# Low-resolution multi-head attention followed by grouped spatial and spectral gating

A Trainium2 kernel in raw Bass, and a series of changes to it. Each change is traced through the code, then its result is given.

The kernel first walks 16 images of eight 128-channel tiles each, pooling, normalising and running eight attention heads at 16 by 16 resolution, and then walks 128 full-size tiles, to each of which an upsampled low-resolution result is added before it is gated and stored. SP moves data, Pool takes partial sums, ACT does squares and table functions, DVE does elementwise work and reductions, and PE writes eight PSUM banks that serve several purposes in turn. Each engine runs its own instruction stream with its own `Fori` loops. Streams are joined by `Steps` semaphores: each named step adds 1, and `after` waits for `i * len(self.names) + self.names.index(name) + 1`. DMA completions add 16 each, and `landed` waits for whole multiples of 16.

## The inputs

The reference program's inputs, by name, type and shape:

~~~text
x: float32 [16, 1024, 64, 64]
L0_conv_w_qkv: float32 [768, 1024]
L0_conv_temperature: float32 [8, 1, 1]
L0_conv_w_proj: float32 [1024, 256]
L0_conv_bn_gamma: float32 [1024]
L0_conv_bn_beta: float32 [1024]
L1_conv_w1: float32 [32, 32]
L1_conv_b1: float32 [32]
L1_conv_gn_gamma: float32 [32]
L1_conv_gn_beta: float32 [32]
L1_conv_w_dw: float32 [32, 1, 3, 3]
L1_conv_b_dw: float32 [32]
L1_conv_w_pw: float32 [32, 32]
L1_conv_b_pw: float32 [32]
L1_conv_w_fp: float32 [32, 32]
L1_conv_b_fp: float32 [32]
~~~

## The kernel

This version passes the check below. Parts that the changes do not touch are left out, as marked.

~~~python
import math
from contextlib import ExitStack
import numpy as np
import concourse.bass as bass
from concourse import mybir
F32 = mybir.dt.float32
BF16 = mybir.dt.bfloat16
ALU = mybir.AluOpType
ACT = mybir.ActivationFunctionType
AX = mybir.AxisListType
B, CH, H, W = 16, 1024, 64, 64
PIX = H * W
P = 128
TPB = CH // P
NT = B * TPB
GC = 32
NG = P // GC
HEADS, DPH = 8, 32
TD = HEADS * DPH
PH = PW = 16
LOW = PH * PW
EPS = 1e-5
KW = W // 2 + 1
HH = H // 2
ROW3 = 3 * PH
def constants():
# ... lines 27 to 88 left out
    c["group_cols"] = np.tile(np.kron(np.eye(NG), np.ones((GC, 1))), (1, HH))
    c["chan_sel"] = np.tile(np.eye(GC), (NG, 1))
    return {"c_" + n: np.ascontiguousarray(a, dtype=np.float32) for n, a in c.items()}
TAP_FILLS = [(0, 12), (12, 12), (24, 8)]
SHIFT_PLAN = [(kh * 3 + kw, d) for kh in range(3) for kw in range(3) for d in (-1, 0, 1)
              if any(0 <= ho + (kh - 1) - 2 * d < 2 for ho in range(2))]
class Steps:
    def __init__(self, sem, names):
        self.sem, self.names, self.pos = sem, names, 0
    def done(self, name):
        assert self.names[self.pos] == name, (self.names[self.pos], name)
        self.pos = (self.pos + 1) % len(self.names)
        return self.sem
    def at(self, i, name):
        return i * len(self.names) + self.names.index(name) + 1
def after(eng, steps, i, name):
    if isinstance(i, int) and i < 0:
        return
    eng.wait_ge(steps.sem, steps.at(i, name))
def landed(eng, sem, n):
    if isinstance(n, int) and n <= 0:
        return
    eng.wait_ge(sem, n * 16)
def build(nc, a, out):
# ... lines 113 to 115 left out
    low3 = nc.dram_tensor("low3", [NT, 3, 18 * PW, P], BF16, kind="Internal").ap()
    turn = nc.dram_tensor("turn", [2, P, PIX], F32, kind="Internal").ap()
    with ctx:
        def sb(name, cols, dt=F32, parts=P):
            return ctx.enter_context(nc.sbuf_tensor(name, [parts, cols], dt))
        def sem(name):
            return ctx.enter_context(nc.semaphore(name))
        def steps(name, names):
            return Steps(sem(name), names)
        bank = [ctx.enter_context(nc.psum_tensor(f"bank{k}", [P, 512], F32)) for k in range(8)]
# ... lines 126 to 152 left out
        ARENA = 46000
        arena = sb("arena", ARENA)
        at = [0]
        def carve(cols, dt=F32, parts=P):
            n = cols if dt == F32 else cols // 2
            v = arena[0:parts, at[0]:at[0] + n]
            at[0] += n
            assert at[0] <= ARENA, at[0]
            return v if dt == F32 else v.bitcast(BF16)
        XR = 4
# ... lines 163 to 193 left out
        X = [carve(PIX) for _ in range(2)]
        YS = [carve(17 * P, BF16, 96).rearrange("p (i c) -> p i c", i=17) for _ in range(2)]
        GT = carve(PIX)
        G2 = carve(PIX)
        AH = carve(PIX)
        MAG = carve(2048)
        SQ = [carve(512) for _ in range(2)]
        SIG = [carve(1024) for _ in range(4)]
        TR = carve(2048)
        JUNK = carve(PIX, BF16)
        TP = carve(9 * NG * 34).rearrange("p (t h g) -> p t h g", t=9, g=NG)
        TG = carve(NG * HH)
        ROWS = carve(PIX, F32, 8)
        RC = carve(P)
        CATS = [carve(P) for _ in range(2)]
        FRL = carve(GC)
        EDGE = carve(6)
        SHW = [carve(P) for _ in range(2)]
        PAR = [carve(32) for _ in range(2)]
        SM = carve(64)
        FR = carve(32)
        ALG = carve(NG)
        SQN = carve(64)
        NYM = carve(64)
        FM = carve(64)
        MAP = carve(2 * P).rearrange("p (m x) -> p m x", m=2)
# ... lines 220 to 251 left out
        XL = [sem(f"tile_slot{k}_landed") for k in range(2)]
        YL = [sem(f"low_slot{k}_landed") for k in range(2)]
# ... lines 254 to 280 left out
        N_CONST = len(consts) + 7 + 6
        @block.sync
        def _(sp):
            for dst, name in consts:
                sp.dma_start(dst[:, :], a[name]).then_inc(cst, 16)
            for k, name in enumerate(["b1", "gn_gamma", "gn_beta", "b_dw", "b_pw", "b_fp"]):
                sp.dma_start(colw[:, k:k + 1], a[name]).then_inc(cst, 16)
            sp.dma_start(wdw[:, :], a["w_dw"]).then_inc(cst, 16)
            sp.dma_start(gram, a["c_up_gram"].rearrange("p (k l) -> p k l", k=2)).then_inc(cst, 16)
            sp.dma_start(wp, a["w_proj_t"].rearrange("(o p) c -> p o c", p=P)).then_inc(cst, 16)
            sp.dma_start(wq, a["w_qkv_t"].rearrange("(t p) o -> p t o", p=P)).then_inc(cst, 16)
            sp.dma_start(tempc, a["temperature"]).then_inc(cst, 16)
            sp.dma_start(beta_row[:, :], a["beta_row"]).then_inc(cst, 16)
            sp.dma_start(cw[:, 0:32], a["w_fp"]).then_inc(cst, 16)
            sp.wait_ge(zeroed, 1)
            for g in range(NG):
# ... lines 297 to 300 left out
            def load1(b, s):
                n = b * TPB + s - XR
                after(sp, asq, n, "sq")
                after(sp, vpool, n, "pool")
                sp.dma_start(xr[s % XR], x_tiles[b * TPB + s]).then_inc(xl[s % XR], 16)
# ... lines 306 to 338 left out
            def turn2(i, u):
                after(sp, vf, i, "gx")
                sp.dma_start(turn[u], X[u]).then_inc(turned, 16)
                landed(sp, turned, i + 1)
                after(sp, ps, i - 1, "h7")
                for j in range(2):
                    sp.dma_start(G2[64 * j:64 * j + 64, :].rearrange("h (c w) -> h c w", c=64),
                                 turn[u, 64 * j:64 * j + 64, :].rearrange("c (h w) -> h c w", h=64)).then_inc(g2l, 16)
            def rows2(i):
                after(sp, vb, i, "fmap")
                after(sp, pb, i - 1, "arg7")
                for m in range(2):
                    for g in range(NG):
                        r = NG * m + g
                        sp.dma_start(ROWS[r:r + 1, :].rearrange("r (h x) -> r h x", h=HH),
                                     MAP[g::NG, m, :]).then_inc(mapl, 16)
            def store2(i, u):
                for q in range(4):
                    after(sp, ab, i, f"mean{q}")
                    sp.dma_start(out_tiles[i][:, q * 1024:(q + 1) * 1024], SIG[q]).then_inc(stored[q], 16)
            def step(pr, u, load=True):
                i = 2 * pr + u
                if load:
                    load2(pr + u, 1 - u)
                turn2(i, u)
                rows2(i)
                store2(i, u)
            load2(0, 0)
            step(0, 0)
            step(0, 1)
            with sp.Fori(1, NT // 2 - 1) as pr:
                step(pr, 0)
                step(pr, 1)
            step(NT // 2 - 1, 0)
            step(NT // 2 - 1, 1, load=False)
            for q in range(4):
                landed(sp, stored[q], NT)
        @block.gpsimd
        def _(pool):
            pool.memset(w1bd[:, :], 0.0)
            pool.memset(wpbd[:, :], 0.0)
            pool.memset(wptbd[:, :], 0.0).then_inc(zeroed, 1)
            pool.dma_start(upmat[:, :], a["c_upsample"]).then_inc(upl, 16)
            landed(pool, lows[0], 6 * B)
            landed(pool, lows[1], 6 * B)
            after(pool, vlow, B - 1, "lo1")
            after(pool, plow, B - 1, "y1")
            pool.memset(TP, 0.0).then_inc(pads, 1)
            def front(i, u):
                after(pool, vf, i, "add7")
                after(pool, vf, i - 1, "cat")
                pool.tensor_tensor(TR[:, 0:2048], X[u][:, 0:2048], X[u][:, 2048:4096],
                                   op=ALU.add).then_inc(gf.done("col0"), 1)
                n = 1024
                for k in range(1, 6):
                    after(pool, gf, i, f"col{k - 1}")
                    dst = RC[:, 64:128] if n == 64 else TR[:, 0:n]
                    pool.tensor_tensor(dst, TR[:, 0:n], TR[:, n:2 * n], op=ALU.add).then_inc(gf.done(f"col{k}"), 1)
                    n //= 2
            front(0, 0)
            front(1, 1)
            with pool.Fori(1, NT // 2) as pr:
                front(2 * pr, 0)
                front(2 * pr + 1, 1)
        @block.scalar
        def _(act):
            after(act, vset, 0, "max")
            act.activation(beta_row[:, :], beta_row[:, :], ACT.Exp, bias=cw[:, 33:34],
                           accum_out=cw[:, 40:41]).then_inc(aset.done("exprow"), 1)
            act.activation(cw[:, 41:42], colw[:, BETA:BETA + 1], ACT.Exp, bias=cw[:, 33:34]).then_inc(aset.done("expcol"), 1)
            def square1(b, s):
                landed(act, xl[s % XR], 2 * b + s // XR + 1)
                if s == 0:
                    after(act, pstat, b - 1, "stats")
                after(act, asq, b * TPB + s - 1, "sq")
                act.activation(junk1, xr[s % XR], ACT.Square, accum_out=st[:, TPB + s:TPB + s + 1]).then_inc(asq.done("sq"), 1)
            def image1(b):
                after(act, vstat, b, "var")
                act.activation(gn[:, 24:32], gn[:, 16:24], ACT.Sqrt).then_inc(astat.done("std"), 1)
                after(act, vqkv, b, "copy")
                act.activation(qk2, qk, ACT.Square).then_inc(aqkv.done("sq"), 1)
                after(act, pqkv, b, "norms")
                act.activation(qk2[:, 0:2, :], bank[4][:, :].rearrange("p (o l) -> p o l", o=2), ACT.Sqrt)
                act.activation(qk2[:, 2:4, :], bank[5][:, :].rearrange("p (o l) -> p o l", o=2),
                               ACT.Sqrt).then_inc(aqkv.done("norm"), 1)
            def head1(n):
                after(act, vhead, n, "max")
                for l in range(2):
                    act.activation(prob[:, l, :], bank[6][:, l * LOW:(l + 1) * LOW], ACT.Exp, bias=hc[:, l:l + 1],
                                   accum_out=hc[:, 2 + l:3 + l]).then_inc(ahead.done(f"exp{l}"), 1)
            for s in range(TPB):
                square1(0, s)
            image1(0)
            def image_step(b):
                for s in range(TPB):
                    square1(b, s)
                    head1((b - 1) * TPB + s)
                image1(b)
            image_step(1)
            with act.Fori(2, B) as b:
                image_step(b)
            for s in range(TPB):
                head1((B - 1) * TPB + s)
            after(act, vmid, 0, "eps")
            act.activation(bvar, bvar, ACT.Sqrt).then_inc(amid.done("std"), 1)
            def front(i, u):
                after(act, vf, i, "add7")
                after(act, pf, i - 1, "stats")
                after(act, am, i - 1, "sq")
                act.activation(JUNK, X[u], ACT.Square, accum_out=PAR[u][:, 1:2]).then_inc(af.done("sq"), 1)
                after(act, vf, i, "var")
                act.activation(PAR[u][:, 5:6], PAR[u][:, 4:5], ACT.Sqrt).then_inc(af.done("std"), 1)
            def gate(i, u):
                after(act, pm, i, "w1")
                act.activation(SHW[u], bank[7][:, 128:256], ACT.Sigmoid, bias=colw[:, B1:B1 + 1]).then_inc(am.done("sig"), 1)
            def gate_stats(i, u):
                after(act, vm, i, "gated")
                after(act, af, i, "sq")
                act.activation(JUNK, GT, ACT.Square, accum_out=SM[:, 1:2]).then_inc(am.done("sq"), 1)
                after(act, vm, i, "gvar")
                act.activation(SM[:, 5:6], SM[:, 4:5], ACT.Sqrt).then_inc(am.done("std"), 1)
                after(act, vm, i, "max")
                act.activation(FR, bank[7][:, 320:352], ACT.Exp, bias=SM[:, 10:11],
                               accum_out=SM[:, 11:12]).then_inc(am.done("exprow"), 1)
                act.activation(SM[:, 12:13], SM[:, 9:10], ACT.Exp, bias=SM[:, 10:11]).then_inc(am.done("expcol"), 1)
            def taps2(i):
                for k, (c0, n) in enumerate(TAP_FILLS):
                    after(act, pt, i, f"t{k}")
                    if k == 0:
                        after(act, pb, i - 1, "wmap")
                    act.activation(TP[:, :, 1 + c0:1 + c0 + n, :],
                                   bank[4 + k % 2][:, 0:36 * n].rearrange("p (c t g) -> p t c g", t=9, g=NG),
                                   ACT.Copy).then_inc(at_.done(f"t{k}"), 1)
            def spectrum(i):
                for k in range(8):
# ... lines 474 to 491 left out
            def back(i, u):
                for q in range(8):
                    after(act, pb, i, f"arg{q}")
                    if q % 2 == 0:
                        landed(act, stored[q // 2], i)
                    act.activation(SIG[q // 2][:, (q % 2) * 512:(q % 2 + 1) * 512], bank[q % 2][:, :], ACT.Sigmoid,
                                   bias=colw[:, BFP:BFP + 1]).then_inc(ab.done(f"sig{q}"), 1)
                for q in range(4):
                    after(act, vb, i, f"mul{q}")
                    act.activation(SIG[q], SIG[q], ACT.Identity, bias=PAR[u][:, 2:3]).then_inc(ab.done(f"mean{q}"), 1)
            def step(i, u):
                front(i, u)
                gate(i, u)
                taps2(i)
                gate_stats(i, u)
                spectrum(i)
                back(i, u)
            step(0, 0)
            step(1, 1)
            with act.Fori(1, NT // 2) as pr:
                step(2 * pr, 0)
                step(2 * pr + 1, 1)
        @block.vector
        def _(dve):
            landed(dve, cst, N_CONST)
            dve.memset(cov, 0.0).then_inc(vmid0.done("zero"), 1)
            dve.tensor_reduce(cw[:, 32:33], cw[:, 0:32], axis=AX.X, op=ALU.add).then_inc(vset.done("wfp"), 1)
# ... lines 519 to 542 left out
            def pool1(b, s):
                landed(dve, xl[s % XR], 2 * b + s // XR + 1)
                dve.tensor_reduce(pooled[0][:, s, :].rearrange("p (r c) -> p r c", r=PH),
                                  xr[s % XR].rearrange("p (r a c e) -> p r c a e", r=PH, a=4, c=PW),
                                  axis=AX.XY, op=ALU.add).then_inc(vpool.done("pool"), 1)
                after(dve, vpool, b * TPB + s, "pool")
                if s == 0:
                    after(dve, pstat, b - 1, "stats")
                dve.tensor_reduce(st[:, s:s + 1], pooled[0][:, s, :], axis=AX.X, op=ALU.add).then_inc(vpool.done("sum"), 1)
            def image1(b):
                after(dve, pstat, b, "stats")
                n = 1.0 / (GC * PIX)
                dve.tensor_scalar(gn[:, 0:8], bank[0][:, 0:8], n, None, ALU.mult).then_inc(vstat.done("mean"), 1)
                after(dve, vstat, b, "mean")
                dve.tensor_tensor(gn[:, 8:16], gn[:, 0:8], gn[:, 0:8], op=ALU.mult).then_inc(vstat.done("msq"), 1)
                after(dve, vstat, b, "msq")
                dve.scalar_tensor_tensor(gn[:, 16:24], bank[0][:, 8:16], n, gn[:, 8:16], op0=ALU.mult,
                                         op1=ALU.subtract).then_inc(vstat.done("var0"), 1)
                after(dve, vstat, b, "var0")
                dve.tensor_scalar(gn[:, 16:24], gn[:, 16:24], EPS, None, ALU.add).then_inc(vstat.done("var"), 1)
                after(dve, astat, b, "std")
                dve.reciprocal(gn[:, 32:40], gn[:, 24:32]).then_inc(vstat.done("rstd"), 1)
                after(dve, vstat, b, "rstd")
                dve.tensor_scalar(gn[:, 40:48], gn[:, 32:40], 1.0 / 16, None, ALU.mult).then_inc(vstat.done("r16"), 1)
                dve.scalar_tensor_tensor(gn[:, 48:56], gn[:, 0:8], -1.0, gn[:, 32:40], op0=ALU.mult,
                                         op1=ALU.mult).then_inc(vstat.done("shift"), 1)
                after(dve, vstat, b, "shift")
                after(dve, pqkv, b - 1, "v")
                for t in range(TPB):
                    dve.tensor_scalar(xn[:, t, :], pooled[0][:, t, :], gn[:, 40 + t:41 + t], gn[:, 48 + t:49 + t],
                                      ALU.mult, ALU.add).then_inc(vstat.done(f"xn{t}"), 1)
                after(dve, pqkv, b, "qk")
                dve.tensor_copy(qk[:, 0:2, :], bank[1][:, :].rearrange("p (o l) -> p o l", o=2))
                dve.tensor_copy(qk[:, 2:4, :], bank[2][:, :].rearrange("p (o l) -> p o l", o=2)).then_inc(vqkv.done("copy"), 1)
                after(dve, pqkv, b, "v")
                dve.tensor_copy(vt, bank[3][:, :].rearrange("p (m d) -> p m d", m=2)).then_inc(vqkv.done("v"), 1)
                after(dve, aqkv, b, "norm")
                dve.tensor_scalar(qk2, qk2, 1e-12, None, ALU.max).then_inc(vqkv.done("floor"), 1)
                after(dve, vqkv, b, "floor")
                dve.reciprocal(qk2, qk2).then_inc(vqkv.done("recip"), 1)
                after(dve, vqkv, b, "recip")
                for o in range(2):
                    ins = dve.scalar_tensor_tensor(qk[:, o, :], qk[:, o, :], tempc[:, o:o + 1], qk2[:, o, :],
                                                   op0=ALU.mult, op1=ALU.mult)
                ins.then_inc(vqkv.done("qn"), 1)
                dve.tensor_tensor(qk[:, 2:4, :], qk[:, 2:4, :], qk2[:, 2:4, :], op=ALU.mult).then_inc(vqkv.done("kn"), 1)
            def head1(n):
                after(dve, phead, n, "scores")
                dve.tensor_reduce(hc[:, 0:2], bank[6][:, :].rearrange("p (l m) -> p l m", l=2), axis=AX.X,
                                  op=ALU.max, negate=True).then_inc(vhead.done("max"), 1)
                after(dve, ahead, n, "exp1")
                dve.reciprocal(hc[:, 4:6], hc[:, 2:4]).then_inc(vhead.done("rsum"), 1)
                after(dve, vhead, n, "rsum")
                for l in range(2):
                    dve.tensor_scalar(prob[:, l, :], prob[:, l, :], hc[:, 4 + l:5 + l], None,
                                      ALU.mult).then_inc(vhead.done(f"scale{l}"), 1)
                after(dve, phead, n, "transpose")
                after(dve, phead, n - 1, "out")
                dve.tensor_copy(probT, bank[7][:, :].rearrange("p (m l) -> p m l", m=2)).then_inc(vhead.done("probT"), 1)
            def finish1(b):
                after(dve, phead, b * TPB + TPB - 1, "out")
                dst = oall[:, :, b, :] if isinstance(b, int) else oall[:, :, bass.ds(b, 1), :].squeeze(2)
                dve.tensor_copy(dst, bank[1][:, :].rearrange("p (o l) -> p o l", o=2)).then_inc(vfin.done("o"), 1)
                dve.tensor_copy(oT, bank[2][:, :].rearrange("p (l d) -> p l d", l=2)).then_inc(vfin.done("oT"), 1)
                after(dve, pfin, b, "ko")
                dve.tensor_copy(ko, bank[4][:, :].rearrange("p (l d) -> p l d", l=2)).then_inc(vfin.done("ko"), 1)
                after(dve, pfin, b, "cov")
                after(dve, vmid0, 0, "zero")
                after(dve, vfin, b - 1, "cov")
                dve.tensor_tensor(cov, cov, bank[5][:, :].rearrange("p (o d) -> p o d", o=2),
                                  op=ALU.add).then_inc(vfin.done("cov"), 1)
            for s in range(TPB):
                pool1(0, s)
            image1(0)
            def image_step(b):
                for s in range(TPB):
                    pool1(b, s)
                    head1((b - 1) * TPB + s)
                finish1(b - 1)
                image1(b)
            image_step(1)
            with dve.Fori(2, B) as b:
                image_step(b)
            for s in range(TPB):
                head1((B - 1) * TPB + s)
            finish1(B - 1)
            after(dve, vfin, B - 1, "cov")
            after(dve, pfin, B - 1, "cov")
            dve.memset(ones, 1.0).then_inc(vmid.done("ones"), 1)
            for o in range(2):
                dve.tensor_reduce(omean[:, o:o + 1], oall[:, o, :, :].rearrange("p b l -> p (b l)"), axis=AX.X,
                                  op=ALU.add).then_inc(vmid.done(f"osum{o}"), 1)
            after(dve, vmid, 0, "osum1")
            dve.tensor_scalar(omean, omean, 1.0 / (B * LOW), None, ALU.mult).then_inc(vmid.done("omean"), 1)
            after(dve, pmid, 0, "z")
            for k in range(4):
                o, c = divmod(k, 2)
                s = slice(c * 512, c * 512 + 512)
                dve.tensor_tensor(zw[:, o, s], bank[k][:, :], wp[:, o, s], op=ALU.mult).then_inc(vmid.done(f"zw{k}"), 1)
            after(dve, vmid, 0, "omean")
            for o in range(2):
                dve.tensor_scalar(wm[:, o, :], wp[:, o, :], omean[:, o:o + 1], None,
                                  ALU.mult).then_inc(vmid.done(f"wm{o}"), 1)
            after(dve, pmid, 0, "sq")
            for c in range(2):
                dve.tensor_copy(bmean[:, c * 512:c * 512 + 512], bank[4 + c][:, :]).then_inc(vmid.done(f"mean{c}"), 1)
# ... lines 649 to 653 left out
            after(dve, vmid, 0, "msq")
            dve.tensor_tensor(bvar, bvar, ylow, op=ALU.subtract).then_inc(vmid.done("var"), 1)
            after(dve, vmid, 0, "var")
            dve.tensor_scalar(bvar, bvar, EPS, None, ALU.add).then_inc(vmid.done("eps"), 1)
            after(dve, amid, 0, "std")
            dve.reciprocal(bvar, bvar).then_inc(vmid.done("rstd"), 1)
            after(dve, vmid, 0, "rstd")
            landed(dve, bnl, 2)
            dve.tensor_tensor(bgam, bgam, bvar, op=ALU.mult).then_inc(vmid.done("scale"), 1)
            after(dve, vmid, 0, "scale")
# ... lines 664 to 667 left out
            def low(b):
# ... lines 669 to 671 left out
                for k in range(2):
# ... lines 673 to 683 left out
                    after(dve, vlow, b, f"add{k}")
                    landed(dve, lows[k], 6 * b)
                    dve.tensor_copy(part[k][0], ylow).then_inc(vlow.done(f"hi{k}"), 1)
                    after(dve, vlow, b, f"hi{k}")
# ... lines 688 to 699 left out
            def front(pr, u):
                i = 2 * pr + u
                par = PAR[u]
                landed(dve, XL[u], pr + 1)
                for q in range(8):
                    after(dve, pf, i, f"up{q}")
                    s = slice(q * 512, q * 512 + 512)
                    dve.tensor_tensor(X[u][:, s], X[u][:, s], bank[q % 2][:, :], op=ALU.add).then_inc(vf.done(f"add{q}"), 1)
                after(dve, vf, i, "add7")
                dve.tensor_reduce(RC[:, 0:64], X[u].rearrange("p (h w) -> p h w", h=64), axis=AX.X,
                                  op=ALU.add).then_inc(vf.done("rows"), 1)
                after(dve, vf, i, "rows")
                dve.tensor_reduce(par[:, 0:1], RC[:, 0:64], axis=AX.X, op=ALU.add).then_inc(vf.done("total"), 1)
                after(dve, pf, i, "stats")
                n = 1.0 / (GC * PIX)
                dve.tensor_scalar(par[:, 2:3], bank[7][:, 0:1], n, None, ALU.mult).then_inc(vf.done("mean"), 1)
                after(dve, vf, i, "mean")
                dve.tensor_scalar(par[:, 3:4], par[:, 2:3], par[:, 2:3], -EPS, ALU.mult, ALU.add).then_inc(vf.done("msq"), 1)
                after(dve, vf, i, "msq")
                dve.scalar_tensor_tensor(par[:, 4:5], bank[7][:, 1:2], n, par[:, 3:4], op0=ALU.mult,
                                         op1=ALU.subtract).then_inc(vf.done("var"), 1)
                after(dve, af, i, "std")
                dve.reciprocal(par[:, 6:7], par[:, 5:6]).then_inc(vf.done("rstd"), 1)
                after(dve, vf, i, "rstd")
                dve.scalar_tensor_tensor(par[:, 7:8], par[:, 2:3], -1.0, par[:, 6:7], op0=ALU.mult,
                                         op1=ALU.mult).then_inc(vf.done("shift"), 1)
                dve.tensor_scalar(par[:, 8:9], par[:, 6:7], 1.0 / 64, None, ALU.mult).then_inc(vf.done("r64"), 1)
                after(dve, vf, i, "r64")
                after(dve, gf, i, "col5")
                dve.tensor_scalar(X[u], X[u], par[:, 6:7], par[:, 7:8], ALU.mult, ALU.add).then_inc(vf.done("gx"), 1)
                after(dve, pm, i - 2, "w1")
                dve.tensor_scalar(CATS[u], RC, par[:, 8:9], par[:, 7:8], ALU.mult, ALU.add).then_inc(vf.done("cat"), 1)
            def gate(pr, u):
                i = 2 * pr + u
# ... lines 734 to 773 left out
                after(dve, vm, i, "gmsq")
                after(dve, am, i, "sq")
                dve.scalar_tensor_tensor(SM[:, 4:5], SM[:, 1:2], 1.0 / PIX, SM[:, 3:4], op0=ALU.mult,
                                         op1=ALU.subtract).then_inc(vm.done("gvar"), 1)
                after(dve, am, i, "expcol")
                dve.reciprocal(SM[:, 6:7], SM[:, 5:6]).then_inc(vm.done("grstd"), 1)
                dve.reciprocal(SM[:, 13:14], SM[:, 11:12]).then_inc(vm.done("rsum"), 1)
# ... lines 781 to 786 left out
                dve.tensor_scalar(ALG, gsel[:, :], SM[:, 16:17], None, ALU.mult).then_inc(vm.done("alg"), 1)
                dve.tensor_tensor(SM[:, 17:18], SM[:, 16:17], SM[:, 2:3], op=ALU.mult).then_inc(vm.done("am"), 1)
                after(dve, vm, i, "am")
                dve.scalar_tensor_tensor(SM[:, 18:19], colw[:, BETA:BETA + 1], SM[:, 14:15], SM[:, 17:18],
                                         op0=ALU.mult, op1=ALU.subtract).then_inc(vm.done("kc"), 1)
                after(dve, pm, i, "const")
                dve.tensor_tensor(SM[:, 19:20], bank[7][:, 66:67], wts0[:, :], op=ALU.add).then_inc(vm.done("kcon"), 1)
            def spectrum(pr, u):
                i = 2 * pr + u
# ... lines 796 to 812 left out
            def back(pr, u):
                i = 2 * pr + u
                after(dve, pb, i, "gsum")
                after(dve, pb, i - 1, "wmap")
                dve.tensor_copy(TG, bank[4][:, 0:128]).then_inc(vb.done("gsum"), 1)
                after(dve, pb, i, "wmap")
                after(dve, vm, i, "kcon")
                landed(dve, mapl, 8 * i)
                dve.tensor_scalar(MAP[:, 0, :], bank[5][:, 0:128], SM[:, 19:20], None, ALU.add).then_inc(vb.done("wmap"), 1)
                after(dve, pb, i, "fmap")
                dve.tensor_copy(MAP[:, 1, :], bank[6][:, 0:128]).then_inc(vb.done("fmap"), 1)
                for q in range(4):
                    after(dve, ab, i, f"sig{2 * q + 1}")
                    dve.scalar_tensor_tensor(SIG[q], SIG[q], PAR[u][:, 5:6], X[u][:, q * 1024:(q + 1) * 1024],
                                             op0=ALU.add, op1=ALU.mult).then_inc(vb.done(f"mul{q}"), 1)
            def step(pr, u):
                front(pr, u)
                gate(pr, u)
                spectrum(pr, u)
                back(pr, u)
            step(0, 0)
            step(0, 1)
            with dve.Fori(1, NT // 2) as pr:
                step(pr, 0)
                step(pr, 1)
        @block.tensor
        def _(pe):
            mm = pe.matmul
            landed(pe, cst, N_CONST)
            landed(pe, upl, 1)
            landed(pe, blocks, 3 * NG)
            after(pe, vset, 0, "selw")
            mm(bank[0][0:8, 128:256], cw[:, 44:52], ident[:, :], start=True, stop=True).then_inc(pset.done("argw"), 1)
            after(pe, vset, 0, "s1")
            mm(bank[0][:, 0:1], wpbd[:, :], cw[:, 35:36], start=True, stop=True).then_inc(pset.done("p"), 1)
            after(pe, vset, 0, "c1")
            mm(bank[0][:, 1:2], gones[:, :], cw[:, 43:44], start=True, stop=True).then_inc(pset.done("const"), 1)
            after(pe, vset, 0, "argw")
            def image1(b):
                after(pe, vpool, b * TPB + TPB - 1, "sum")
                after(pe, asq, b * TPB + TPB - 1, "sq")
                after(pe, vstat, b - 1, "var0")
                mm(bank[0][:, 0:16], gones[:, :], st, start=True, stop=True).then_inc(pstat.done("stats"), 1)
                after(pe, vstat, b, "xn7")
                after(pe, vfin, b - 1, "oT")
                for o in range(4):
                    for t in range(TPB):
                        ins = mm(bank[1 + o // 2][:, (o % 2) * LOW:(o % 2 + 1) * LOW], wq[:, t, o * P:(o + 1) * P],
                                 xn[:, t, :], start=(t == 0), stop=(t == TPB - 1))
                ins.then_inc(pqkv.done("qk"), 1)
                for m in range(2):
                    for t in range(TPB):
                        ins = mm(bank[3][:, m * TD:(m + 1) * TD], xn[:, t, m * P:(m + 1) * P],
                                 wq[:, t, 2 * TD:3 * TD], start=(t == 0), stop=(t == TPB - 1))
                ins.then_inc(pqkv.done("v"), 1)
                after(pe, aqkv, b, "sq")
                after(pe, vfin, b - 1, "cov")
                mm(bank[4][:, :], gones[:, :], qk2[:, 0:2, :], start=True, stop=True)
                mm(bank[5][:, :], gones[:, :], qk2[:, 2:4, :], start=True, stop=True).then_inc(pqkv.done("norms"), 1)
            def head1(b, h):
                n = b * TPB + h
                lo, o = 32 * (h % 4), h // 4
                after(pe, vqkv, b, "kn")
                after(pe, ahead, n - 1, "exp1")
                for l in range(2):
                    ins = mm(bank[6][:, l * LOW:(l + 1) * LOW], qk[lo:lo + 32, o, l * P:(l + 1) * P],
                             qk[lo:lo + 32, 2 + o, :], start=True, stop=True)
                ins.then_inc(phead.done("scores"), 1)
                after(pe, vhead, n, "scale1")
                after(pe, vhead, n - 1, "probT")
                for m in range(2):
                    for l in range(2):
                        ins = pe.transpose(bank[7][:, m * LOW + l * P:m * LOW + (l + 1) * P],
                                           prob[:, l, m * P:(m + 1) * P], ident[:, :])
                ins.then_inc(phead.done("transpose"), 1)
                after(pe, vhead, n, "probT")
                d = slice(DPH * h, DPH * h + DPH)
                for m in range(2):
                    mm(bank[1][lo:lo + 32, o * LOW:(o + 1) * LOW], vt[:, m, d], probT[:, m, :],
                       start=(m == 0), stop=(m == 1))
                for l in range(2):
                    for m in range(2):
                        ins = mm(bank[2][:, l * TD + DPH * h:l * TD + DPH * h + DPH], probT[:, m, l * P:(l + 1) * P],
                                 vt[:, m, d], start=(m == 0), stop=(m == 1))
                ins.then_inc(phead.done("out"), 1)
            def finish1(b):
                after(pe, vfin, b, "oT")
                for l in range(2):
                    for k in range(2):
                        ins = mm(bank[4][:, l * TD:(l + 1) * TD], gram[:, k, l * P:(l + 1) * P], oT[:, k, :],
                                 start=(k == 0), stop=(k == 1))
                ins.then_inc(pfin.done("ko"), 1)
                after(pe, vfin, b, "ko")
                for o in range(2):
                    for k in range(2):
                        ins = mm(bank[5][:, o * TD:(o + 1) * TD], oT[:, k, o * P:(o + 1) * P], ko[:, k, :],
                                 start=(k == 0), stop=(k == 1))
                ins.then_inc(pfin.done("cov"), 1)
            image1(0)
            def image_step(b):
                for h in range(HEADS):
                    head1(b - 1, h)
                finish1(b - 1)
                image1(b)
            image_step(1)
            with pe.Fori(2, B) as b:
                image_step(b)
            for h in range(HEADS):
                head1(B - 1, h)
            finish1(B - 1)
            after(pe, vfin, B - 1, "cov")
            for o in range(2):
                for c in range(2):
                    for k in range(2):
                        ins = mm(bank[2 * o + c][:, :], cov[:, k, o * P:(o + 1) * P], wp[:, k, c * 512:(c + 1) * 512],
                                 start=(k == 0), stop=(k == 1))
            ins.then_inc(pmid.done("z"), 1)
            after(pe, vmid, 0, "wm1")
            for c in range(2):
                for o in range(2):
                    ins = mm(bank[4 + c][:, :], ones, wm[:, o, c * 512:(c + 1) * 512], start=(o == 0), stop=(o == 1))
            ins.then_inc(pmid.done("mean"), 1)
            for c in range(2):
                for o in range(2):
                    ins = mm(bank[6 + c][:, :], ones, zw[:, o, c * 512:(c + 1) * 512], start=(o == 0), stop=(o == 1))
            ins.then_inc(pmid.done("sq"), 1)
            def low(b):
                after(pe, vlow, b, "ob")
# ... lines 941 to 947 left out
            low(0)
            with pe.Fori(1, B) as b:
                low(b)
            after(pe, vlow, B - 1, "mul11")
            def front(pr, u):
                i = 2 * pr + u
                landed(pe, YL[u], 6 * (pr + 1))
                for q in range(8):
                    if q < 2:
                        after(pe, ab, i - 1, f"sig{6 + q}")
                        after(pe, vf, i - 1, f"add{6 + q}")
                    else:
                        after(pe, vf, i, f"add{q - 2}")
                    mm(bank[q % 2][:, 0:128], YS[u][:, 2 * q, :], upmat[:, 128:256], start=True, stop=True)
                    mm(bank[q % 2][:, 128:384], YS[u][:, 2 * q + 1, :], upmat[:, :], start=True, stop=True)
                    mm(bank[q % 2][:, 384:512], YS[u][:, 2 * q + 2, :], upmat[:, 0:128], start=True,
                       stop=True).then_inc(pf.done(f"up{q}"), 1)
                after(pe, vf, i, "total")
                after(pe, af, i, "sq")
                after(pe, vm, i - 1, "kcon")
                mm(bank[7][:, 0:2], gones[:, :], PAR[u][:, 0:2], start=True, stop=True).then_inc(pf.done("stats"), 1)
            def gate(pr, u):
                i = 2 * pr + u
                after(pe, vf, i, "cat")
                mm(bank[7][:, 128:256], w1bd[:, :], CATS[u], start=True, stop=True).then_inc(pm.done("w1"), 1)
            def taps2(pr, u):
                i = 2 * pr + u
                after(pe, vf, i, "gx")
                for k, (c0, n) in enumerate(TAP_FILLS):
                    if k == 2:
                        after(pe, at_, i, "t0")
                    else:
                        after(pe, vb, i - 1, ("gsum", "wmap")[k])
                    for c in range(n):
                        ins = mm(bank[4 + k % 2][:, 36 * c:36 * c + 36], X[u][:, (c0 + c) * P:(c0 + c + 1) * P],
                                 taps[:, :], start=True, stop=True)
                    ins.then_inc(pt.done(f"t{k}"), 1)
            def logits(pr, u):
                i = 2 * pr + u
                after(pe, vm, i, "dwb")
                after(pe, am, i, "sig")
                mm(bank[7][:, 64:65], wptbd[:, :], SM[:, 8:9], start=True, stop=True).then_inc(pm.done("pw"), 1)
                after(pe, vm, i, "lsel")
                mm(bank[7][:, 320:352], gones[:, :], FRL, start=True, stop=True).then_inc(pm.done("lrow"), 1)
                after(pe, vm, i, "kc")
                mm(bank[7][:, 66:67], gcols[:, :], SM[:, 18:19], start=True, stop=True).then_inc(pm.done("const"), 1)
            def spectrum(pr, u):
                i = 2 * pr + u
                landed(pe, g2l, 2 * (i + 1))
                for k in range(8):
                    if k < 2:
                        after(pe, as_, i - 1, f"w{6 + k}")
                    else:
                        after(pe, as_, i, f"h{k - 2}")
                    for c in range(4):
                        ins = mm(bank[2 + k % 2][:, c * P:(c + 1) * P], G2[:, (4 * k + c) * P:(4 * k + c + 1) * P],
                                 dft_h[:, :], start=True, stop=True)
                    ins.then_inc(ps.done(f"h{k}"), 1)
                after(pe, as_, i, "h7")
                after(pe, vb, i - 1, "fmap")
                for c in range(32):
                    ins = mm(bank[6][:, 384 + 2 * c:386 + 2 * c], AH[:, c * P:(c + 1) * P], nyq_w[:, :],
# ... lines 1010 to 1036 left out
            def back(pr, u):
                i = 2 * pr + u
                after(pe, vm, i, "alg")
                after(pe, at_, i, "t2")
                for c in range(32):
                    ins = mm(bank[4][:, NG * c:NG * c + NG], GT[:, c * P:(c + 1) * P], ALG, start=True, stop=True)
                ins.then_inc(pb.done("gsum"), 1)
                after(pe, vb, i, "gsum")
                for n, (tap, d) in enumerate(SHIFT_PLAN):
                    mm(bank[5][:, 0:128], TP[:, tap, 1 + d:33 + d, :], shifts[:, n * P:(n + 1) * P],
                       start=(n == 0), stop=False)
                mm(bank[5][:, 0:128], TG, ident[:, :], start=False, stop=True).then_inc(pb.done("wmap"), 1)
                after(pe, vs, i, "fm1")
                for k in range(2):
                    ins = mm(bank[6][:, 64 * k:64 + 64 * k], resize[:, k * P:(k + 1) * P], FM, start=True, stop=True)
                ins.then_inc(pb.done("fmap"), 1)
                landed(pe, mapl, 8 * (i + 1))
                for q in range(8):
                    if q < 2:
                        after(pe, vf, i, f"add{6 + q}")
                    else:
                        after(pe, ab, i, f"sig{q - 2}")
                    mm(bank[q % 2][:, :], argw[:, :], ROWS[:, q * 512:(q + 1) * 512], start=True,
                       stop=True).then_inc(pb.done(f"arg{q}"), 1)
            def step(pr, u):
                front(pr, u)
                gate(pr, u)
                taps2(pr, u)
                logits(pr, u)
                spectrum(pr, u)
                back(pr, u)
# ... lines 1068 to 1072 left out
def laid_out(inputs):
    g = {k: np.ascontiguousarray(v) for k, v in inputs.items()}
    def col(v):
        return np.tile(v.reshape(GC, -1), (NG, 1))
    return {
# ... lines 1078 to 1086 left out
        "beta_row": np.tile(g["L1_conv_gn_beta"].reshape(1, GC), (P, 1)),
    }
def kernel(**inputs):
# ... lines 1090 to 1093 left out
    for name, v in {**laid_out(inputs), **constants()}.items():
        v = np.ascontiguousarray(v)
        arrays[f"in_{name}"] = v
        args[name] = nc.dram_tensor(f"in_{name}", v.shape, mybir.dt.from_np(v.dtype), kind="ExternalInput").ap()
    out = nc.dram_tensor("out", (B, CH, H, W), F32, kind="ExternalOutput").ap()
# ... lines 1099 to 1102 left out
~~~

## The check

Each version is built for the chip and then run in the instruction-level simulator with its race detector on. The run must end, and the outputs must be finite and agree with the reference within bounds. A version can fail by a data race (a PSUM bank conflict among them), a semaphore race, a deadlock, NaN or inf, wrong values, a read of memory that it has not written, or a refusal by the build. The simulator fills memory that was never written with NaN and refuses most reads of bytes that still belong to an earlier tile.

## Change 1, to the kernel above

This one passes the check and is taken as given; some later changes start from it.

~~~diff
--- before.py
+++ after.py
@@ -429,14 +429,11 @@
             for s in range(TPB):
                 square1(0, s)
             image1(0)
-            def image_step(b):
+            with act.Fori(1, B) as b:
                 for s in range(TPB):
                     square1(b, s)
                     head1((b - 1) * TPB + s)
                 image1(b)
-            image_step(1)
-            with act.Fori(2, B) as b:
-                image_step(b)
             for s in range(TPB):
                 head1((B - 1) * TPB + s)
             after(act, vmid, 0, "eps")
@@ -614,15 +611,12 @@
             for s in range(TPB):
                 pool1(0, s)
             image1(0)
-            def image_step(b):
+            with dve.Fori(1, B) as b:
                 for s in range(TPB):
                     pool1(b, s)
                     head1((b - 1) * TPB + s)
                 finish1(b - 1)
                 image1(b)
-            image_step(1)
-            with dve.Fori(2, B) as b:
-                image_step(b)
             for s in range(TPB):
                 head1((B - 1) * TPB + s)
             finish1(B - 1)
@@ -909,14 +903,11 @@
                                  start=(k == 0), stop=(k == 1))
                 ins.then_inc(pfin.done("cov"), 1)
             image1(0)
-            def image_step(b):
+            with pe.Fori(1, B) as b:
                 for h in range(HEADS):
                     head1(b - 1, h)
                 finish1(b - 1)
                 image1(b)
-            image_step(1)
-            with pe.Fori(2, B) as b:
-                image_step(b)
             for h in range(HEADS):
                 head1(B - 1, h)
             finish1(B - 1)
@@ -977,7 +968,7 @@
                     if k == 2:
                         after(pe, at_, i, "t0")
                     else:
-                        after(pe, vb, i - 1, ("gsum", "wmap")[k])
+                        after(pe, at_, i - 1, "t2")
                     for c in range(n):
                         ins = mm(bank[4 + k % 2][:, 36 * c:36 * c + 36], X[u][:, (c0 + c) * P:(c0 + c + 1) * P],
                                  taps[:, :], start=True, stop=True)
@@ -985,7 +976,6 @@
             def logits(pr, u):
                 i = 2 * pr + u
                 after(pe, vm, i, "dwb")
-                after(pe, am, i, "sig")
                 mm(bank[7][:, 64:65], wptbd[:, :], SM[:, 8:9], start=True, stop=True).then_inc(pm.done("pw"), 1)
                 after(pe, vm, i, "lsel")
                 mm(bank[7][:, 320:352], gones[:, :], FRL, start=True, stop=True).then_inc(pm.done("lrow"), 1)
~~~

## Change 2, on top of change 1

~~~diff
--- before.py
+++ after.py
@@ -410,7 +410,6 @@
                 landed(act, xl[s % XR], 2 * b + s // XR + 1)
                 if s == 0:
                     after(act, pstat, b - 1, "stats")
-                after(act, asq, b * TPB + s - 1, "sq")
                 act.activation(junk1, xr[s % XR], ACT.Square, accum_out=st[:, TPB + s:TPB + s + 1]).then_inc(asq.done("sq"), 1)
             def image1(b):
                 after(act, vstat, b, "var")
@@ -441,7 +440,6 @@
             def front(i, u):
                 after(act, vf, i, "add7")
                 after(act, pf, i - 1, "stats")
-                after(act, am, i - 1, "sq")
                 act.activation(JUNK, X[u], ACT.Square, accum_out=PAR[u][:, 1:2]).then_inc(af.done("sq"), 1)
                 after(act, vf, i, "var")
                 act.activation(PAR[u][:, 5:6], PAR[u][:, 4:5], ACT.Sqrt).then_inc(af.done("std"), 1)
@@ -968,7 +966,7 @@
                     if k == 2:
                         after(pe, at_, i, "t0")
                     else:
-                        after(pe, at_, i - 1, "t2")
+                        after(pe, vb, i - 1, ("gsum", "wmap")[k])
                     for c in range(n):
                         ins = mm(bank[4 + k % 2][:, 36 * c:36 * c + 36], X[u][:, (c0 + c) * P:(c0 + c + 1) * P],
                                  taps[:, :], start=True, stop=True)
@@ -976,6 +974,7 @@
             def logits(pr, u):
                 i = 2 * pr + u
                 after(pe, vm, i, "dwb")
+                after(pe, am, i, "sig")
                 mm(bank[7][:, 64:65], wptbd[:, :], SM[:, 8:9], start=True, stop=True).then_inc(pm.done("pw"), 1)
                 after(pe, vm, i, "lsel")
                 mm(bank[7][:, 320:352], gones[:, :], FRL, start=True, stop=True).then_inc(pm.done("lrow"), 1)
~~~

The change drops the ACT waits ahead of the Square activations in `square1` and `front`, and restores the earlier PE waits in `taps2` and `logits`. Two things are to be checked: whether successive writes of `junk1` in `square1` are ordered as the race detector requires, and whether the write of `JUNK` in `front` is ordered after the previous tile's write in `gate_stats`.

Every `square1` call writes the same scratch, `junk1`, and its own column `st[:, TPB + s:TPB + s + 1]`. In image 0 the call s = 0 raises `asq` to 1. The call s = 1 now waits only on `landed(act, xl[s % XR], 2 * b + s // XR + 1)`, which is `xl[1]` at 16. The load behind that count has n = 1 - 4 = -3, so it needs no finished Square. No semaphore joins the two writes of `junk1`, and they race in the first image.

In `front`, the previous writer of `JUNK` is the Square in `gate_stats`, which raises `am` "sq". DVE waits for that count before "gvar", and ACT waits for `vm` "gvar" before its Sqrt. This write stays ordered.

Between two writes of the same bytes on ACT the detector wants a wait or an explicit drain, even though both are within one engine. The Trainium skill's page "PSUM — Partial Sum Buffer" calls ScalarE's queue strict FIFO, the kept sums of an image have separate columns, and no printed line reads `junk1`, so the order of these writes should not matter on a chip.

Verdict: it fails with a data race.

Result: the version failed with a data race.

~~~text
RaceCondition: Single-core race (core 0)
WRITE(arena) without proper synchronization with prior op WRITE(arena) which is Activation instruction #3, but this WRITE is only synchronized with Activation instructions through #0.
Prior Instruction I-812 : ACT Activation wait:S[x_slot0_landed]>=16 out=[dt.bfloat16@arena_set+85172:[[92000, 128], [1, 4096]], dt.float32@arena_set+37896:[[46000, 128], [1, 1]]] in=[dt.float32@arena_set+11264:[[46000, 128], [1, 4096]], 0, 1, 0] func=ActivationFunctionType.Square  update:S[scalar_squares]++1
Current Instruction I-814 : ACT Activation wait:S[x_slot1_landed]>=16 out=[dt.bfloat16@arena_set+85172:[[92000, 128], [1, 4096]], dt.float32@arena_set+37897:[[46000, 128], [1, 1]]] in=[dt.float32@arena_set+15360:[[46000, 128], [1, 4096]], 0, 1, 0] func=ActivationFunctionType.Square  update:S[scalar_squares]++1
~~~

## Change 3, on top of change 1

~~~diff
--- before.py
+++ after.py
@@ -955,11 +955,12 @@
                        stop=True).then_inc(pf.done(f"up{q}"), 1)
                 after(pe, vf, i, "total")
                 after(pe, af, i, "sq")
-                after(pe, vm, i - 1, "kcon")
+                after(pe, vf, i - 1, "var")
                 mm(bank[7][:, 0:2], gones[:, :], PAR[u][:, 0:2], start=True, stop=True).then_inc(pf.done("stats"), 1)
             def gate(pr, u):
                 i = 2 * pr + u
                 after(pe, vf, i, "cat")
+                after(pe, am, i - 1, "sig")
                 mm(bank[7][:, 128:256], w1bd[:, :], CATS[u], start=True, stop=True).then_inc(pm.done("w1"), 1)
             def taps2(pr, u):
                 i = 2 * pr + u
@@ -968,7 +969,7 @@
                     if k == 2:
                         after(pe, at_, i, "t0")
                     else:
-                        after(pe, at_, i - 1, "t2")
+                        after(pe, vb, i - 1, ("gsum", "wmap")[k])
                     for c in range(n):
                         ins = mm(bank[4 + k % 2][:, 36 * c:36 * c + 36], X[u][:, (c0 + c) * P:(c0 + c + 1) * P],
                                  taps[:, :], start=True, stop=True)
@@ -976,6 +977,7 @@
             def logits(pr, u):
                 i = 2 * pr + u
                 after(pe, vm, i, "dwb")
+                after(pe, am, i, "sig")
                 mm(bank[7][:, 64:65], wptbd[:, :], SM[:, 8:9], start=True, stop=True).then_inc(pm.done("pw"), 1)
                 after(pe, vm, i, "lsel")
                 mm(bank[7][:, 320:352], gones[:, :], FRL, start=True, stop=True).then_inc(pm.done("lrow"), 1)
~~~

The change makes the `stats` matmul wait on `vf` "var", adds an `am` "sig" wait in `gate`, and restores the `vb` waits in `taps2` and the `am` wait in `logits`. Two things are to be checked: whether the previous tile's `kcon` and `exprow` reads of `bank[7]` precede the `stats` write, and whether previous-tile reads of `bank[4]` and `bank[5]` precede the `taps2` writes.

DVE reads `bank[7][:, 66:67]` in "kcon", and its `back` holds `after(dve, vm, i, "kcon")`. The Exp behind "exprow" reads `bank[7][:, 320:352]`; DVE waits for `am` "expcol", the fifth of five counts per tile, before "grstd" and so before "kcon". Only then does DVE's stream come to the next `front`, whose "total" the `stats` matmul awaits with `after(pe, vf, i, "total")`. Both reads precede the write. "var" of tile i - 1 is a lower count of the same `vf`, and "sig" of tile i - 1 is the first of that tile's five `am` counts, so both new waits are already met. The restored "sig" wait in `logits` follows PE's own "w1", the count on which ACT's Sigmoid waits.

ACT reads fills "t0" and "t2" from `bank[4]` and "t1" from `bank[5]`. PE's `back` waits for `at_` "t2", the third of three counts, which covers them. DVE reads `bank[4]` in "gsum" and `bank[5]` in "wmap", and `taps2` waits for each before filling that bank. DVE issues both ahead of the "gx" that PE has just awaited, so neither wait can hang.

Verdict: it passes the check.

Result: the version passed the check.

## Change 4, on top of change 3

~~~diff
--- before.py
+++ after.py
@@ -955,12 +955,11 @@
                        stop=True).then_inc(pf.done(f"up{q}"), 1)
                 after(pe, vf, i, "total")
                 after(pe, af, i, "sq")
-                after(pe, vf, i - 1, "var")
+                after(pe, vm, i - 1, "kcon")
                 mm(bank[7][:, 0:2], gones[:, :], PAR[u][:, 0:2], start=True, stop=True).then_inc(pf.done("stats"), 1)
             def gate(pr, u):
                 i = 2 * pr + u
                 after(pe, vf, i, "cat")
-                after(pe, am, i - 1, "sig")
                 mm(bank[7][:, 128:256], w1bd[:, :], CATS[u], start=True, stop=True).then_inc(pm.done("w1"), 1)
             def taps2(pr, u):
                 i = 2 * pr + u
~~~

The change makes the `stats` matmul in PE's `front` wait on the previous tile's `vm` "kcon" instead of `vf` "var", and removes the `am` "sig" wait from `gate`. Two things are to be checked: whether the previous tile's Sigmoid read of `bank[7][:, 128:256]` precedes the `w1` matmul, and whether all previous-tile reads of `bank[7]` precede the `stats` write.

ACT's Sigmoid reads `bank[7][:, 128:256]` and raises `am` "sig". PE's `logits` holds `after(pe, am, i, "sig")` before its "pw" matmul, so PE has waited for tile i - 1's Sigmoid inside tile i - 1. The `w1` matmul of tile i comes later in PE's stream, behind that wait, and the read precedes it.

The `stats` matmul writes `bank[7][:, 0:2]`. DVE's "mean" and "var" read those columns for tile i - 1, and both are lower `vf` counts than the "total" of tile i that PE awaits. The Exp reads columns 320:352 and raises "exprow"; DVE waits for "expcol", the `am` count after it, before "grstd" and so before "kcon". DVE reads column 66 in "kcon", and `after(pe, vm, i - 1, "kcon")` waits for that count directly, with every `vm` step below it.

The wait cannot hang. DVE raises "kcon" from `pm` "const" of tile i - 1, which PE issued in `logits` before its next `front`.

Verdict: it passes the check.

Result: the version passed the check.
